# Fused pre-LN decoder layer in raw Bass (two WKV scans and a gated FFN), with the FFN of one batch overlapped with the attention of the next

A Trainium2 kernel in raw Bass, reviewed for correctness before it was run.

## The reference

~~~python
import numpy as np
import jax
import jax.numpy as jnp
def _softmax(x, axis=-1):
    return jax.nn.softmax(x, axis=axis)
def _gelu(x):
    return jax.nn.gelu(x, approximate=True)
def _silu(x):
    return jax.nn.silu(x)
def _sigmoid(x):
    return jax.nn.sigmoid(x)
def _layernorm(x, axis=-1, eps=1e-05):
    m = jnp.mean(x, axis=axis, keepdims=True)
    v = jnp.var(x, axis=axis, keepdims=True)
    return (x - m) / jnp.sqrt(v + eps)
def _scatter_add(tgt, idx, src, axis=0):
    return tgt.at[idx].add(src)
def _segment_sum(src, seg, n):
    return jax.ops.segment_sum(src, seg, n)
kernel_name = 'mk_decoder_preln_d1_seqx_r4_e6a87b'
def setup_inputs(seed: int=0):
    np.random.seed(seed)
    _w = jnp.asarray
    def _rec_inputs():
        import jax
        import jax.numpy as jnp
        _rk = jax.random.key(seed)
        x = 0.0001212 + 1 * jax.random.normal(jax.random.fold_in(_rk, 1), (4, 512, 512), jnp.float32)
        _lenS = 512 - jax.random.randint(jax.random.fold_in(_rk, 7), (4,), 0, max(1, 512 // 4) + 1, jnp.int32)
        _lenS2 = 512 - jax.random.randint(jax.random.fold_in(_rk, 8), (4,), 0, max(1, 512 // 4) + 1, jnp.int32)
        _ctx_2048P = jax.random.normal(jax.random.fold_in(_rk, 11), (4, 16, 512), jnp.float32)
        _ctx_2048c = jax.random.dirichlet(jax.random.fold_in(_rk, 511), 0.3 * jnp.ones((16,), jnp.float32), (4, 512))
        _ctx_2048t = jnp.einsum('bsk,bkd->bsd', _ctx_2048c, _ctx_2048P)
        _ctx_2048t = _ctx_2048t * jax.lax.rsqrt(jnp.mean(jnp.square(_ctx_2048t)) + 1e-12) * 0.953939
        ctx_2048 = 0.000173663 + 1.0001 * (_ctx_2048t + 0.3 * jax.random.normal(jax.random.fold_in(_rk, 611), (4, 512, 512), jnp.float32))
        return (x, ctx_2048)
    x, ctx_2048 = _rec_inputs()
    def _L0_attn_setup():
        import jax, jax.numpy as jnp
        import numpy as np
        B, T, D = (4, 1024, 512)
        LAYER_ID, N_LAYERS = (0, 12)
        LN_EPS = 1e-05
        def _wkv(w, u, k, v):
            Bb, Tt, Dd = k.shape
            neg_ew = -jnp.exp(w)
            def step(carry, kv):
                aa, bb, pp = carry
                kt, vt = kv
                qt = jnp.maximum(pp, kt + u)
                e1 = jnp.exp(pp - qt)
                e2 = jnp.exp(kt + u - qt)
                out = (e1 * aa + e2 * vt) / (e1 * bb + e2)
                pp_new = jnp.maximum(pp + neg_ew, kt)
                f1 = jnp.exp(pp - pp_new)
                f2 = jnp.exp(kt - pp_new)
                return ((f1 * aa + f2 * vt, f1 * bb + f2, pp_new), out)
            init = (jnp.zeros((Bb, Dd), k.dtype), jnp.zeros((Bb, Dd), k.dtype), jnp.full((Bb, Dd), -1e+38, k.dtype))
            kT = jnp.swapaxes(k, 0, 1)
            vT = jnp.swapaxes(v, 0, 1)
            _, outT = jax.lax.scan(step, init, (kT, vT))
            return jnp.swapaxes(outT, 0, 1)
        key = jax.random.key(seed)
        ks = jax.random.split(key, 9)
        s = 0.02
        x = jax.random.normal(ks[0], (B, T, D), jnp.float32)
        Wk = jax.random.normal(ks[1], (D, D), jnp.float32) * s
        Wv = jax.random.normal(ks[2], (D, D), jnp.float32) * s
        Wr = jax.random.normal(ks[3], (D, D), jnp.float32) * s
        Wo = jax.random.normal(ks[4], (D, D), jnp.float32) * s
        tm_k = jax.random.uniform(ks[5], (1, 1, D), jnp.float32)
        tm_v = jax.random.uniform(ks[6], (1, 1, D), jnp.float32)
        tm_r = jax.random.uniform(ks[7], (1, 1, D), jnp.float32)
        ratio_0_to_1 = LAYER_ID / max(N_LAYERS - 1, 1)
        ratio_1_to_almost_0 = 1.0 - LAYER_ID / N_LAYERS
        i = jnp.arange(D, dtype=jnp.float32)
        time_decay = -5.0 + 8.0 * (i / (D - 1)) ** (0.7 + 1.3 * ratio_0_to_1)
        zigzag = (jnp.arange(D) % 3 - 1).astype(jnp.float32) * ratio_1_to_almost_0
        time_first = jnp.full((D,), jnp.log(jnp.float32(0.3))) + zigzag
        ln_g = jnp.ones((D,), jnp.float32)
        ln_b = jnp.zeros((D,), jnp.float32)
        return {'x': x, 'Wk': Wk, 'Wv': Wv, 'Wr': Wr, 'Wo': Wo, 'tm_k': tm_k, 'tm_v': tm_v, 'tm_r': tm_r, 'time_decay': time_decay, 'time_first': time_first, 'ln_g': ln_g, 'ln_b': ln_b}
    _L0_attn_all = _L0_attn_setup()
    _L0_attn_in = {k: v for k, v in _L0_attn_all.items() if k in ('Wk', 'Wv', 'Wr', 'Wo', 'tm_k', 'tm_v', 'tm_r', 'time_decay', 'time_first', 'ln_g', 'ln_b')}
    del _L0_attn_all
    def _L0_xattn_setup():
        import jax, jax.numpy as jnp
        import numpy as np
        B_DIM, T_DIM, C_DIM = (16, 256, 512)
        def _wkv(w, u, k, v):
            Bn, Tn, Cn = k.shape
            NEG_INF = jnp.float32(-1e+38)
            def step(carry, kv_t):
                p, q, o = carry
                kt, vt = kv_t
                no = jnp.maximum(o, u + kt)
                A = jnp.exp(o - no)
                E = jnp.exp(u + kt - no)
                y = (A * p + E * vt) / (A * q + E)
                no2 = jnp.maximum(w + o, kt)
                A2 = jnp.exp(w + o - no2)
                E2 = jnp.exp(kt - no2)
                return ((A2 * p + E2 * vt, A2 * q + E2, no2), y)
            init = (jnp.zeros((Bn, Cn), k.dtype), jnp.zeros((Bn, Cn), k.dtype), jnp.full((Bn, Cn), NEG_INF, k.dtype))
            kT = jnp.moveaxis(k, 1, 0)
            vT = jnp.moveaxis(v, 1, 0)
            _, yT = jax.lax.scan(step, init, (kT, vT))
            return jnp.moveaxis(yT, 0, 1)
        key = jax.random.key(seed)
        k1, k2, k3, k4 = jax.random.split(key, 4)
        w = -jnp.exp(jax.random.normal(k1, (C_DIM,), jnp.float32))
        u = jax.random.normal(k2, (C_DIM,), jnp.float32)
        k = jax.random.normal(k3, (B_DIM, T_DIM, C_DIM), jnp.float32)
        v = jax.random.normal(k4, (B_DIM, T_DIM, C_DIM), jnp.float32)
        return {'B': B_DIM, 'T': T_DIM, 'C': C_DIM, 'w': w, 'u': u, 'k': k, 'v': v}
    _L0_xattn_all = _L0_xattn_setup()
    _L0_xattn_in = {k: v for k, v in _L0_xattn_all.items() if k in ('w', 'u')}
    del _L0_xattn_all
    def _L0_ffn_setup():
        import jax, jax.numpy as jnp
        import numpy as np
        HIDDEN = 512
        INTER = 1408
        B, S = (2, 512)
        def _ternary(key, shape):
            return jax.random.randint(key, shape, -1, 2).astype(jnp.float32)
        key = jax.random.key(seed)
        ks = jax.random.split(key, 7)
        x = jax.random.normal(ks[0], (B, S, HIDDEN), dtype=jnp.float32)
        gate_w = _ternary(ks[1], (INTER, HIDDEN))
        up_w = _ternary(ks[2], (INTER, HIDDEN))
        down_w = _ternary(ks[3], (HIDDEN, INTER))
        gate_s = jax.random.uniform(ks[4], (INTER,), minval=0.01, maxval=0.1, dtype=jnp.float32)
        up_s = jax.random.uniform(ks[5], (INTER,), minval=0.01, maxval=0.1, dtype=jnp.float32)
        down_s = jax.random.uniform(ks[6], (HIDDEN,), minval=0.01, maxval=0.1, dtype=jnp.float32)
        return {'x': x, 'gate_w': gate_w, 'up_w': up_w, 'down_w': down_w, 'gate_s': gate_s, 'up_s': up_s, 'down_s': down_s}
    _L0_ffn_all = _L0_ffn_setup()
    _L0_ffn_in = {k: v for k, v in _L0_ffn_all.items() if k in ('gate_w', 'up_w', 'down_w', 'gate_s', 'up_s', 'down_s')}
    del _L0_ffn_all
    return {'x': x, 'ctx_2048': ctx_2048, 'L0_attn_Wk': _L0_attn_in['Wk'], 'L0_attn_Wv': _L0_attn_in['Wv'], 'L0_attn_Wr': _L0_attn_in['Wr'], 'L0_attn_Wo': _L0_attn_in['Wo'], 'L0_attn_tm_k': _L0_attn_in['tm_k'], 'L0_attn_tm_v': _L0_attn_in['tm_v'], 'L0_attn_tm_r': _L0_attn_in['tm_r'], 'L0_attn_time_decay': _L0_attn_in['time_decay'], 'L0_attn_time_first': _L0_attn_in['time_first'], 'L0_attn_ln_g': _L0_attn_in['ln_g'], 'L0_attn_ln_b': _L0_attn_in['ln_b'], 'L0_xattn_w': _L0_xattn_in['w'], 'L0_xattn_u': _L0_xattn_in['u'], 'L0_ffn_gate_w': _L0_ffn_in['gate_w'], 'L0_ffn_up_w': _L0_ffn_in['up_w'], 'L0_ffn_down_w': _L0_ffn_in['down_w'], 'L0_ffn_gate_s': _L0_ffn_in['gate_s'], 'L0_ffn_up_s': _L0_ffn_in['up_s'], 'L0_ffn_down_s': _L0_ffn_in['down_s']}
def reference(x, ctx_2048, L0_attn_Wk, L0_attn_Wv, L0_attn_Wr, L0_attn_Wo, L0_attn_tm_k, L0_attn_tm_v, L0_attn_tm_r, L0_attn_time_decay, L0_attn_time_first, L0_attn_ln_g, L0_attn_ln_b, L0_xattn_w, L0_xattn_u, L0_ffn_gate_w, L0_ffn_up_w, L0_ffn_down_w, L0_ffn_gate_s, L0_ffn_up_s, L0_ffn_down_s):
    import jax
    import jax.numpy as jnp
    def _L0_attn_ref(x, Wk, Wv, Wr, Wo, tm_k, tm_v, tm_r, time_decay, time_first, ln_g, ln_b):
        import jax, jax.numpy as jnp
        import numpy as np
        B, T, D = (4, 1024, 512)
        LAYER_ID, N_LAYERS = (0, 12)
        LN_EPS = 1e-05
        def _wkv(w, u, k, v):
            Bb, Tt, Dd = k.shape
            neg_ew = -jnp.exp(w)
            def step(carry, kv):
                aa, bb, pp = carry
                kt, vt = kv
                qt = jnp.maximum(pp, kt + u)
                e1 = jnp.exp(pp - qt)
                e2 = jnp.exp(kt + u - qt)
                out = (e1 * aa + e2 * vt) / (e1 * bb + e2)
                pp_new = jnp.maximum(pp + neg_ew, kt)
                f1 = jnp.exp(pp - pp_new)
                f2 = jnp.exp(kt - pp_new)
                return ((f1 * aa + f2 * vt, f1 * bb + f2, pp_new), out)
            init = (jnp.zeros((Bb, Dd), k.dtype), jnp.zeros((Bb, Dd), k.dtype), jnp.full((Bb, Dd), -1e+38, k.dtype))
            kT = jnp.swapaxes(k, 0, 1)
            vT = jnp.swapaxes(v, 0, 1)
            _, outT = jax.lax.scan(step, init, (kT, vT))
            return jnp.swapaxes(outT, 0, 1)
        xs = jnp.pad(x, ((0, 0), (1, 0), (0, 0)))[:, :-1, :]
        xk = x * tm_k + xs * (1.0 - tm_k)
        xv = x * tm_v + xs * (1.0 - tm_v)
        xr = x * tm_r + xs * (1.0 - tm_r)
        k = jnp.einsum('btd,ed->bte', xk, Wk)
        v = jnp.einsum('btd,ed->bte', xv, Wv)
        r = jax.nn.sigmoid(jnp.einsum('btd,ed->bte', xr, Wr))
        wkv = _wkv(time_decay, time_first, k, v)
        mu = jnp.mean(wkv, axis=-1, keepdims=True)
        var = jnp.mean(jnp.square(wkv - mu), axis=-1, keepdims=True)
        ln = (wkv - mu) * jax.lax.rsqrt(var + LN_EPS) * ln_g + ln_b
        rwkv = r * ln
        return jnp.einsum('btd,ed->bte', rwkv, Wo)
    def _L0_xattn_ref(B, T, C, w, u, k, v):
        import jax, jax.numpy as jnp
        import numpy as np
        B_DIM, T_DIM, C_DIM = (16, 256, 512)
        def _wkv(w, u, k, v):
            Bn, Tn, Cn = k.shape
            NEG_INF = jnp.float32(-1e+38)
            def step(carry, kv_t):
                p, q, o = carry
                kt, vt = kv_t
                no = jnp.maximum(o, u + kt)
                A = jnp.exp(o - no)
                E = jnp.exp(u + kt - no)
                y = (A * p + E * vt) / (A * q + E)
                no2 = jnp.maximum(w + o, kt)
                A2 = jnp.exp(w + o - no2)
                E2 = jnp.exp(kt - no2)
                return ((A2 * p + E2 * vt, A2 * q + E2, no2), y)
            init = (jnp.zeros((Bn, Cn), k.dtype), jnp.zeros((Bn, Cn), k.dtype), jnp.full((Bn, Cn), NEG_INF, k.dtype))
            kT = jnp.moveaxis(k, 1, 0)
            vT = jnp.moveaxis(v, 1, 0)
            _, yT = jax.lax.scan(step, init, (kT, vT))
            return jnp.moveaxis(yT, 0, 1)
        return _wkv(w, u, k, v)
    def _L0_ffn_ref(x, gate_w, up_w, down_w, gate_s, up_s, down_s):
        import jax, jax.numpy as jnp
        import numpy as np
        HIDDEN = 512
        INTER = 1408
        B, S = (2, 512)
        def _ternary(key, shape):
            return jax.random.randint(key, shape, -1, 2).astype(jnp.float32)
        b, s, h = x.shape
        xf = x.reshape(b * s, h)
        g = jnp.einsum('th,ih->ti', xf, gate_w) * gate_s
        u = jnp.einsum('th,ih->ti', xf, up_w) * up_s
        hdn = jax.nn.silu(g) * u
        out = jnp.einsum('ti,hi->th', hdn, down_w) * down_s
        return out.reshape(b, s, -1)
    x = x + _L0_attn_ref(_layernorm(x, axis=-1), L0_attn_Wk, L0_attn_Wv, L0_attn_Wr, L0_attn_Wo, L0_attn_tm_k, L0_attn_tm_v, L0_attn_tm_r, L0_attn_time_decay, L0_attn_time_first, L0_attn_ln_g, L0_attn_ln_b)
    x = x + _L0_xattn_ref(4, 512, 512, L0_xattn_w, L0_xattn_u, _layernorm(x, axis=-1), ctx_2048)
    x = x + _L0_ffn_ref(_layernorm(x, axis=-1), L0_ffn_gate_w, L0_ffn_up_w, L0_ffn_down_w, L0_ffn_gate_s, L0_ffn_up_s, L0_ffn_down_s)
    return x
_drawn_inputs = setup_inputs
def setup_inputs(seed=0):
    import zlib
    import numpy as np
    out = dict(_drawn_inputs(seed))
    spreads = {'L0_attn_ln_g': (1.0, 0.2), 'L0_attn_ln_b': (0.0, 0.364)}
    factors = {'L0_attn_time_decay': 200.0, 'L0_attn_time_first': 200.0}
    for name, (base, spread) in spreads.items():
        noise = np.random.default_rng([zlib.crc32(name.encode()), seed]).standard_normal(out[name].shape)
        drawn = base * np.exp(spread * noise) if base else spread * noise
        out[name] = jnp.asarray(drawn.astype(out[name].dtype))
    for name, factor in factors.items():
        out[name] = (out[name] * factor).astype(out[name].dtype)
    return out
~~~

## The kernel

A first version; none has passed the check yet.

The kernel runs the whole layer for four batches on one core: RWKV time-mix attention, a WKV cross block, and a ternary gated FFN. Each recurrence becomes a `tensor_tensor_scan` along time with channels on partitions. Batch 0's attention is peeled; a hardware loop over batches 1 to 3 interleaves FFN units of batch b-1 between attention steps of batch b, and the last FFN is a tail. Each semaphore records its increments per batch, so `need(eng, s, b, k)` can wait for `b * per + k` without resets.

~~~python
from contextlib import ExitStack
import concourse.bass as bass
from concourse import mybir
F32 = mybir.dt.float32
ALU = mybir.AluOpType
ACT = mybir.ActivationFunctionType
P = 128
EPS = 1e-5
LN2 = 0.6931471805599453
DEN_SHIFT = 31
EXP_SET = "natural_log_exp_and_others"
SILU_SET = "silu_and_others"
TM_K, TM_V, TM_R, DECAY, FIRST, LN_G, LN_B, XW, XU = range(9)
N_VEC = 9
def decoder_layer(nc, x, ctx_t, wk_t, wv_t, wr_t, wo_t, vecs_in, gate_t, up_t, down_t, ffn_scales, down_s, out):
    B, T, D = x.shape
    I = gate_t.shape[1]
    C = D // P
    TB = T // P
    NI = I // P
    HALF = T // 2
    HB = HALF // P
    NU = 2 * NI
    NB = 4
    USE_LN1, USE_R, USE_KV = 0, C, 2 * C
    USE_LN2, USE_BACK = 4 * C, 4 * C + TB
    USE_WO = USE_BACK + C
    USE_LN3 = USE_WO + TB
    USE_Y = USE_LN3 + C
    USE_LN4 = USE_Y + TB
    USES = USE_LN4 + C
    assert C == TB == NB and USES % NB == 0
    ctx = ExitStack()
    with ctx:
        def sb(name, *shape, dt=F32):
            return ctx.enter_context(nc.sbuf_tensor("t_" + name, [P, *shape], dt))
        wk, wv, wr, wo = (sb(n, C, D) for n in ("wk", "wv", "wr", "wo"))
        gate, up = sb("gate", C, I), sb("up", C, I)
        down = sb("down", NI, D)
        vecs = sb("vecs", N_VEC, C)
        fsc = sb("fsc", 2, NI)
        dsb = sb("dsb", D)
        ident = sb("ident", P)
        ramp = sb("ramp", T)
        mhalf = sb("mhalf", TB)
        den_bias = sb("den_bias", 1)
        ew, nw = sb("ew", C), sb("nw", C)
        half_g, half_b = sb("half_g", C), sb("half_b", C)
        neg_wp, bonus = sb("neg_wp", C), sb("bonus", C)
        keep, s_old, c_new = sb("keep", C), sb("s_old", C), sb("c_new", C)
        xres = sb("xres", TB, D)
        xf = sb("xf", TB, D)
        z = sb("z", TB, D)
        zt = sb("zt", C, T + 1)
        mixk = sb("mixk", C, T)
        mixv = sb("mixv", C, T)
        tanh_r = sb("tanh_r", C, T)
        z4 = sb("z4", C, T)
        slot = sb("slot", 2, 4, T)
        pmax = sb("pmax", T + 1)
        gap = sb("gap", T)
        inp = sb("inp", T)
        num_st, den_st = sb("num_st", T + 1), sb("den_st", T + 1)
        silu, h = sb("silu", 2, HALF), sb("h", 2, HALF)
        otile = sb("otile", 2, D)
        stats = sb("stats", TB, 6)
        mv = sb("mv", TB, 2)
        veps, rstd, nmr = sb("veps", TB), sb("rstd", TB), sb("nmr", TB)
        scrap = sb("scrap", 2)
        ctxt = mixv
        wkv = zt
        bank = [ctx.enter_context(nc.psum_tensor(f"bank{j}", [P, T], F32)) for j in range(NB)]
        gu = [ctx.enter_context(nc.psum_tensor(f"gu{j}", [P, 2, HALF], F32)) for j in range(2)]
        dacc = [ctx.enter_context(nc.psum_tensor(f"dacc{j}", [P, D], F32)) for j in range(HB)]
        per = {}
        def sem(name, count):
            s = ctx.enter_context(nc.semaphore(name))
            per[s.name] = count
            return s
        x_in, ctx_in = sem("x_in", 16), sem("ctx_in", 16)
        filled = sem("filled", USES)
        stat_done, aggr_done = sem("stat_done", 4 * TB), sem("aggr_done", 4 * TB)
        veps_done, rstd_done = sem("veps_done", 4), sem("rstd_done", 4)
        nmr_done = sem("nmr_done", 1)
        z_done = sem("z_done", 3 * TB)
        zn_done = sem("zn_done", TB)
        zt_done = sem("zt_done", C)
        diff_done = sem("diff_done", C)
        mix_done = sem("mix_done", 3 * C)
        tanh_done = sem("tanh_done", C)
        pmax_done, gap_done = sem("pmax_done", C), sem("gap_done", C)
        newv_done = sem("newv_done", C)
        arg_done, exp_done = sem("arg_done", 4 * C), sem("exp_done", 4 * C)
        ks_done, xexp_done = sem("ks_done", C), sem("xexp_done", 2 * C)
        one_done = sem("one_done", C)
        inp_done = sem("inp_done", 2 * C)
        scan_done = sem("scan_done", 4 * C)
        part_done = sem("part_done", 4 * C)
        num_done, den_done = sem("num_done", 2 * C), sem("den_done", 2 * C)
        log_done, rec_done = sem("log_done", 2 * C), sem("rec_done", 2 * C)
        refine_done = sem("refine_done", 4 * C)
        wkv_done = sem("wkv_done", 2 * C)
        lnt_done, rw_done = sem("lnt_done", C), sem("rw_done", C)
        x1_done, xf_done = sem("x1_done", TB), sem("xf_done", TB)
        z4_done = sem("z4_done", C)
        gu_filled = [sem(f"gu_filled{j}", NU // 2) for j in range(2)]
        silu_done, h_done, downed = sem("silu_done", NU), sem("h_done", NU), sem("downed", NU)
        oscaled = sem("oscaled", TB)
        o_done = sem("o_done", TB)
        stored = [sem(f"stored{j}", 16 * TB // 2) for j in range(2)]
        vec_in, fsc_in = sem("vec_in", 0), sem("fsc_in", 0)
        w_in = {n: sem(f"{n}_in", 0) for n in ("wr", "wk", "wv", "wo", "gate", "up", "down")}
        ident_done, const_done, pre_act, pre_dve = (
            sem("ident_done", 0), sem("const_done", 0), sem("pre_act", 0), sem("pre_dve", 0))
        def need(eng, s, b, k):
            v = b * per[s.name] + k
            if isinstance(v, int) and v <= 0:
                return
            eng.wait_ge(s, v)
        def need_filled(eng, b, n):
            need(eng, filled, b, n + 1)
        READ = [(zt_done, c) for c in range(C)] + [(tanh_done, c) for c in range(C)]
        for c in range(C):
            READ += [(gap_done, c), (newv_done, c)]
        READ += [(s, c) for s in (zn_done, lnt_done, x1_done, ks_done, xf_done, z4_done) for c in range(C)]
        assert len(READ) == USES
        def need_drained(eng, b, n):
            s, c = READ[n - NB]
            need(eng, s, b if n >= NB else b - 1, c + 1)
        A_STEPS = ["ln1", "mix", "r"]
        A_STEPS += ["front0"]
        for c in range(C):
            A_STEPS += [f"front{c + 1}"] * (c + 1 < C) + [f"back{c}", f"fin{c}"]
        A_STEPS += ["ln2", "wo", "ln3", "xfront0"]
        for c in range(C):
            A_STEPS += [f"xfront{c + 1}"] * (c + 1 < C) + [f"xback{c}", f"xfin{c}"]
        A_STEPS += ["y", "ln4"]
        AHEAD = {"mix": 1, "front1": 1, "fin0": 2, "fin1": 2, "fin2": 2, "fin3": 2, "wo": 1, "ln3": 1,
                 "xfront0": 1, "xfin0": 2, "xfin1": 2, "xfin2": 2, "xfin3": 2, "y": 1}
        assert sum(AHEAD.values()) == NU, sum(AHEAD.values())
        F_STEPS = []
        for u in range(NU):
            F_STEPS += [f"unit{u}"]
            if u % NI == 0 and u:
                F_STEPS += [f"out{u // NI - 1}"]
        F_STEPS += ["last", "out1"]
        def overlapped():
            steps, f = [], 0
            left = list(F_STEPS)
            for s in A_STEPS:
                for _ in range(AHEAD.get(s, 0)):
                    steps.append(left.pop(0))
                    while left and not left[0].startswith("unit"):
                        steps.append(left.pop(0))
                steps.append(s)
            assert not left
            return steps
        ORDER_AF = overlapped()
        def run(eng, step):
            for s in A_STEPS:
                step(s, 0, None)
            with eng.Fori(1, B) as b:
                for s in ORDER_AF:
                    step(s, b, b - 1)
            for s in F_STEPS:
                step(s, None, B - 1)
        block = ctx.enter_context(nc.Block())
        @block.sync
        def _(sp):
            sp.dma_start(vecs[:, :, :], vecs_in.rearrange("p (n c) -> p n c", c=C)).then_inc(vec_in, 16)
            def load_x(b):
                need(sp, xf_done, b, 0)
                src = x[b, :, :] if isinstance(b, int) else x[bass.ds(b, 1), :, :].rearrange("a t d -> (a t) d")
                sp.dma_start(xres[:, :, :], src.rearrange("(n p) d -> p n d", p=P)).then_inc(x_in, 16)
            def load_ctx(b):
                need_filled(sp, b, USE_KV + 2 * C - 1)
                src = ctx_t[b, :, :] if isinstance(b, int) else ctx_t[bass.ds(b, 1), :, :].rearrange("a d t -> (a d) t")
                sp.dma_start(ctxt[:, :, :], src.rearrange("(c p) t -> p c t", p=P)).then_inc(ctx_in, 16)
            load_x(0)
            for name, tile, src in (("wr", wr, wr_t), ("wk", wk, wk_t), ("wv", wv, wv_t), ("wo", wo, wo_t)):
                sp.dma_start(tile[:, :, :], src.rearrange("(c p) e -> p c e", p=P)).then_inc(w_in[name], 16)
            sp.dma_start(fsc[:, :, :], ffn_scales.rearrange("p (n i) -> p n i", i=NI)).then_inc(fsc_in, 16)
            sp.dma_start(dsb[:, :], down_s.to_broadcast([P, D])).then_inc(fsc_in, 16)
            for name, tile, src in (("gate", gate, gate_t), ("up", up, up_t)):
                sp.dma_start(tile[:, :, :], src.rearrange("(c p) i -> p c i", p=P)).then_inc(w_in[name], 16)
            sp.dma_start(down[:, :, :], down_t.rearrange("(i p) e -> p i e", p=P)).then_inc(w_in["down"], 16)
            def step(s, b, f):
                if s == "ln1" and not (isinstance(b, int) and b == 0):
                    load_x(b)
                if s == "back3":
                    load_ctx(b)
                if s.startswith("out"):
                    for j in range(HB):
                        n = int(s[3:]) * HB + j
                        need(sp, o_done, f, n + 1)
                        dst = out[f, :, :] if isinstance(f, int) else out[bass.ds(f, 1), :, :].rearrange("a t d -> (a t) d")
                        sp.dma_start(dst[n * P:(n + 1) * P, :], otile[:, n % 2, :]).then_inc(stored[n % 2], 16)
            run(sp, step)
            for j in range(2):
                sp.wait_ge(stored[j], B * per[stored[j].name])
        @block.gpsimd
        def _(pool):
            pool.memset(ident[:, :], 0.0).then_inc(ident_done, 1)
            pool.wait_ge(ident_done, 1)
            pool.affine_select(out=ident[:, :], in_=ident[:, :], compare_op=ALU.not_equal, fill=1.0,
                               base=0, pattern=[[-1, P]], channel_multiplier=1).then_inc(ident_done, 1)
            pool.memset(mhalf[:, :], -0.5).then_inc(ident_done, 1)
            pool.wait_ge(ident_done, 3)
            def step(s, b, f):
                if s in ("ln1", "ln2", "ln3", "ln4"):
                    k = int(s[2:])
                    need(pool, veps_done, b, k)
                    pool.tensor_tensor(rstd[:, :], veps[:, :], mhalf[:, :], ALU.pow).then_inc(rstd_done, 1)
            run(pool, step)
        @block.tensor
        def _(pe):
            pe.wait_ge(ident_done, 2)
            def turn(b, use, tiles):
                for m in range(NB):
                    need_drained(pe, b, use + m)
                    for k in range(NB):
                        last = pe.transpose(bank[m][:, k * P:(k + 1) * P], tiles(m, k), ident[:, :])
                    last.then_inc(filled, 1)
            def project(b, n, w, c, src):
                need_drained(pe, b, n)
                for k in range(C):
                    last = pe.matmul(bank[n % NB][:, :], w[:, k, c * P:(c + 1) * P], src[:, k, :],
                                     start=(k == 0), stop=(k == C - 1))
                last.then_inc(filled, 1)
            def down_unit(u, f):
                hf, i = divmod(u, NI)
                need(pe, h_done, f, u + 1)
                if i == 0:
                    need(pe, oscaled, f, hf * HB)
                for j in range(HB):
                    last = pe.matmul(dacc[j][:, :], h[:, u % 2, j * P:(j + 1) * P], down[:, i, :],
                                     start=(i == 0), stop=(i == NI - 1))
                last.then_inc(downed, 1)
            def step(s, b, f):
                first = isinstance(b, int) and b == 0
                if s == "ln1":
                    need(pe, z_done, b, TB)
                    turn(b, USE_LN1, lambda m, k: z[:, k, m * P:(m + 1) * P])
                elif s == "r":
                    if first:
                        pe.wait_ge(w_in["wr"], 16)
                    need(pe, mix_done, b, 3 * C)
                    for c in range(C):
                        project(b, USE_R + c, wr, c, z)
                elif s.startswith("front"):
                    c = int(s[5:])
                    if first and c == 0:
                        pe.wait_ge(w_in["wk"], 16)
                    project(b, USE_KV + 2 * c, wk, c, mixk)
                    if first and c == 0:
                        pe.wait_ge(w_in["wv"], 16)
                    project(b, USE_KV + 2 * c + 1, wv, c, mixv)
                elif s == "ln2":
                    need(pe, wkv_done, b, C)
                    turn(b, USE_LN2, lambda m, k: wkv[:, k, 1 + m * P:1 + (m + 1) * P])
                    need(pe, zn_done, b, TB)
                    turn(b, USE_BACK, lambda m, k: z[:, k, m * P:(m + 1) * P])
                elif s == "wo":
                    if first:
                        pe.wait_ge(w_in["wo"], 16)
                    need(pe, rw_done, b, C)
                    for m in range(TB):
                        need_drained(pe, b, USE_WO + m)
                        for k in range(C):
                            last = pe.matmul(bank[m][:, :], mixk[:, k, m * P:(m + 1) * P], wo[:, k, :],
                                             start=(k == 0), stop=(k == C - 1))
                        last.then_inc(filled, 1)
                elif s == "ln3":
                    need(pe, z_done, b, 2 * TB)
                    turn(b, USE_LN3, lambda m, k: z[:, k, m * P:(m + 1) * P])
                elif s == "y":
                    need(pe, wkv_done, b, 2 * C)
                    turn(b, USE_Y, lambda m, k: wkv[:, k, 1 + m * P:1 + (m + 1) * P])
                elif s == "ln4":
                    need(pe, z_done, b, 3 * TB)
                    turn(b, USE_LN4, lambda m, k: z[:, k, m * P:(m + 1) * P])
                elif s.startswith("unit"):
                    u = int(s[4:])
                    hf, i = divmod(u, NI)
                    if u == 0:
                        need(pe, z4_done, f, C)
                        pe.wait_ge(w_in["gate"], 16)
                        pe.wait_ge(w_in["up"], 16)
                        pe.wait_ge(w_in["down"], 16)
                    if u >= 2:
                        need(pe, h_done, f, u - 1)
                    for side, w in enumerate((gate, up)):
                        for k in range(C):
                            last = pe.matmul(gu[u % 2][:, side, :], w[:, k, i * P:(i + 1) * P],
                                             z4[:, k, hf * HALF:(hf + 1) * HALF], start=(k == 0), stop=(k == C - 1))
                    last.then_inc(gu_filled[u % 2], 1)
                    if u:
                        down_unit(u - 1, f)
                elif s == "last":
                    down_unit(NU - 1, f)
            run(pe, step)
        @block.scalar
        def _(act):
            act.preload_act_table_set(EXP_SET)
            act.wait_ge(vec_in, 16)
            act.wait_ge(const_done, 1)
            act.activation(ew[:, :], vecs[:, DECAY, :], ACT.Exp).then_inc(pre_act, 1)
            act.wait_ge(pre_dve, 1)
            act.activation(keep[:, :], keep[:, :], ACT.Exp).then_inc(pre_act, 1)
            act.activation(s_old[:, :], s_old[:, :], ACT.Exp, scale=-1.0).then_inc(pre_act, 1)
            act.wait_ge(fsc_in, 32)
            def step(s, b, f):
                if s == "ln1":
                    for c in range(C):
                        need_filled(act, b, USE_LN1 + c)
                        act.activation(zt[:, c, 1:], bank[c][:, :], ACT.Copy).then_inc(zt_done, 1)
                elif s == "r":
                    act.preload_act_table_set(SILU_SET)
                    for c in range(C):
                        need_filled(act, b, USE_R + c)
                        act.activation(tanh_r[:, c, :], bank[c][:, :], ACT.Tanh, scale=0.5).then_inc(tanh_done, 1)
                elif s.startswith("front"):
                    c = int(s[5:])
                    act.preload_act_table_set(EXP_SET)
                    for m, sign in enumerate((-1.0, 1.0, 1.0, -1.0)):
                        need(act, arg_done, b, 4 * c + m + 1)
                        act.activation(slot[:, c % 2, m, :], slot[:, c % 2, m, :], ACT.Exp, scale=sign).then_inc(exp_done, 1)
                elif s.startswith("back"):
                    c = int(s[4:])
                    act.preload_act_table_set(EXP_SET)
                    need(act, den_done, b, c + 1)
                    act.activation(slot[:, c % 2, 1, :], slot[:, c % 2, 0, :], ACT.Ln, scale=2.0 ** -DEN_SHIFT).then_inc(log_done, 1)
                    need(act, log_done, b, c + 1)
                    act.activation(slot[:, c % 2, 1, :], slot[:, c % 2, 1, :], ACT.Exp, scale=-1.0,
                                   bias=den_bias[:, :]).then_inc(rec_done, 1)
                elif s == "ln2":
                    need(act, nmr_done, b, 1)
                    for t in range(TB):
                        need_filled(act, b, USE_LN2 + t)
                        act.activation(z[:, t, :], bank[t][:, :], ACT.Identity, scale=rstd[:, t:t + 1],
                                       bias=nmr[:, t:t + 1]).then_inc(zn_done, 1)
                    for c in range(C):
                        need_filled(act, b, USE_BACK + c)
                        act.activation(mixk[:, c, :], bank[c][:, :], ACT.Identity, scale=half_g[:, c:c + 1],
                                       bias=half_b[:, c:c + 1]).then_inc(lnt_done, 1)
                elif s.startswith("xfront"):
                    c = int(s[6:])
                    act.preload_act_table_set(EXP_SET)
                    need(act, ks_done, b, c + 1)
                    act.activation(slot[:, c % 2, 1, 1:], slot[:, c % 2, 0, 1:], ACT.Exp, bias=c_new[:, c:c + 1]).then_inc(xexp_done, 1)
                    act.activation(slot[:, c % 2, 0, :], slot[:, c % 2, 0, :], ACT.Exp).then_inc(xexp_done, 1)
                elif s.startswith("xback"):
                    c = int(s[5:])
                    act.preload_act_table_set(EXP_SET)
                    need(act, den_done, b, C + c + 1)
                    act.activation(slot[:, c % 2, 1, :], slot[:, c % 2, 3, :], ACT.Ln).then_inc(log_done, 1)
                    need(act, log_done, b, C + c + 1)
                    act.activation(slot[:, c % 2, 1, :], slot[:, c % 2, 1, :], ACT.Exp, scale=-1.0).then_inc(rec_done, 1)
                elif s == "ln4":
                    for c in range(C):
                        need_filled(act, b, USE_LN4 + c)
                        act.activation(z4[:, c, :], bank[c][:, :], ACT.Copy).then_inc(z4_done, 1)
                elif s.startswith("unit"):
                    u = int(s[4:])
                    act.preload_act_table_set(SILU_SET)
                    need(act, gu_filled[u % 2], f, u // 2 + 1)
                    act.activation(silu[:, u % 2, :], gu[u % 2][:, 0, :], ACT.Silu,
                                   scale=fsc[:, 0, u % NI:u % NI + 1]).then_inc(silu_done, 1)
            run(act, step)
        @block.vector
        def _(dve):
            dve.memset(zt[:, :, 0:1], 0.0)
            dve.memset(pmax[:, 0:1], -1e38)
            dve.memset(num_st[:, 0:1], 0.0)
            dve.memset(den_st[:, 0:1], 0.0)
            dve.memset(scrap[:, :], 0.0)
            dve.memset(gap[:, :], 1.0)
            dve.memset(den_bias[:, :], -DEN_SHIFT * LN2).then_inc(const_done, 1)
            dve.wait_ge(const_done, 1)
            dve.tensor_tensor_scan(ramp[:, :], gap[:, :], gap[:, :], -1.0, ALU.add, ALU.mult).then_inc(const_done, 1)
            dve.wait_ge(vec_in, 16)
            dve.tensor_scalar(neg_wp[:, :], vecs[:, XW, :], 0.0, -1.0, ALU.max, ALU.mult).then_inc(const_done, 1)
            dve.tensor_scalar(keep[:, :], vecs[:, XW, :], 0.0, None, ALU.min).then_inc(const_done, 1)
            dve.wait_ge(const_done, 4)
            dve.tensor_tensor(bonus[:, :], vecs[:, XU, :], neg_wp[:, :], ALU.subtract).then_inc(const_done, 1)
            dve.wait_ge(const_done, 5)
            dve.tensor_scalar(c_new[:, :], bonus[:, :], 0.0, None, ALU.min)
            dve.tensor_scalar(half_g[:, :], vecs[:, LN_G, :], 0.5, None, ALU.mult)
            dve.tensor_scalar(half_b[:, :], vecs[:, LN_B, :], 0.5, None, ALU.mult)
            dve.tensor_scalar(s_old[:, :], bonus[:, :], 0.0, None, ALU.max).then_inc(pre_dve, 1)
            dve.wait_ge(pre_act, 3)
            dve.tensor_scalar(nw[:, :], ew[:, :], -1.0, None, ALU.mult).then_inc(const_done, 1)
            dve.wait_ge(const_done, 6)
            dve.wait_ge(fsc_in, 32)
            def normalise_stats(b, k, tile, ready):
                for t in range(TB):
                    ready(t)
                    dve.bn_stats(stats[:, t, :], tile(t)).then_inc(stat_done, 1)
                need(dve, stat_done, b, (k + 1) * TB)
                dve.memset(scrap[:, 0:1], 0.0)
                for t in range(TB):
                    dve.bn_aggr(mv[:, t, :], stats[:, t, :]).then_inc(aggr_done, 1)
                need(dve, aggr_done, b, (k + 1) * TB)
                dve.tensor_scalar(veps[:, :], mv[:, :, 1], EPS, None, ALU.add).then_inc(veps_done, 1)
                need(dve, rstd_done, b, k + 1)
            def normalise(b, k, src):
                for t in range(TB):
                    dve.tensor_scalar(z[:, t, :], src[:, t, :], mv[:, t, 0:1], rstd[:, t:t + 1],
                                      ALU.subtract, ALU.mult).then_inc(z_done, 1)
            def refine(b, c, r, num, den):
                sl = slot[:, c % 2]
                need(dve, rec_done, b, r + 1)
                dve.tensor_tensor(sl[:, den, :], sl[:, den, :], sl[:, 1, :], ALU.mult).then_inc(refine_done, 1)
                dve.tensor_tensor(sl[:, num, :], sl[:, num, :], sl[:, 1, :], ALU.mult).then_inc(refine_done, 1)
                need(dve, refine_done, b, 2 * r + 2)
                dve.scalar_tensor_tensor(out=wkv[:, c, 1:], in0=sl[:, den, :], scalar=2.0, in1=sl[:, num, :],
                                         op0=ALU.subtract, op1=ALU.mult, reverse0=True).then_inc(wkv_done, 1)
            def step(s, b, f):
                if s == "ln1":
                    need(dve, x_in, b, 16)
                    normalise_stats(b, 0, lambda t: xres[:, t, :], lambda t: None)
                    need_filled(dve, b - 1, USE_LN4 + C - 1)
                    normalise(b, 0, xres)
                elif s == "mix":
                    need(dve, zt_done, b, C)
                    for c in range(C):
                        dve.tensor_tensor(gap[:, :], zt[:, c, 1:], zt[:, c, 0:T], ALU.subtract).then_inc(diff_done, 1)
                        need(dve, diff_done, b, c + 1)
                        for tm, dst in ((TM_R, z), (TM_K, mixk), (TM_V, mixv)):
                            dve.scalar_tensor_tensor(out=dst[:, c, :], in0=gap[:, :], scalar=vecs[:, tm, c:c + 1],
                                                     in1=zt[:, c, 0:T], op0=ALU.mult, op1=ALU.add).then_inc(mix_done, 1)
                elif s.startswith("front"):
                    c = int(s[5:])
                    sl = slot[:, c % 2]
                    kb, k = bank[(USE_KV + 2 * c) % NB], USE_KV + 2 * c
                    need_filled(dve, b, k)
                    dve.tensor_tensor_scan(pmax[:, 1:], nw[:, c:c + 1].to_broadcast([P, T]), kb[:, :], -1e38,
                                           ALU.add, ALU.max).then_inc(pmax_done, 1)
                    need(dve, pmax_done, b, c + 1)
                    dve.tensor_tensor(gap[:, :], pmax[:, 0:T], kb[:, :], ALU.subtract).then_inc(gap_done, 1)
                    need(dve, gap_done, b, c + 1)
                    first = vecs[:, FIRST, c:c + 1]
                    dve.tensor_scalar(sl[:, 0, :], gap[:, :], nw[:, c:c + 1], 0.0, ALU.add, ALU.max).then_inc(arg_done, 1)
                    dve.tensor_scalar(sl[:, 1, :], gap[:, :], ew[:, c:c + 1], None, ALU.min).then_inc(arg_done, 1)
                    dve.tensor_scalar(sl[:, 2, :], gap[:, :], first, 0.0, ALU.subtract, ALU.min).then_inc(arg_done, 1)
                    dve.tensor_scalar(sl[:, 3, :], gap[:, :], first, 0.0, ALU.subtract, ALU.max).then_inc(arg_done, 1)
                elif s.startswith("back"):
                    c = int(s[4:])
                    sl = slot[:, c % 2]
                    n = USE_KV + 2 * c + 1
                    vb = bank[n % NB]
                    need_filled(dve, b, n)
                    need(dve, exp_done, b, 4 * c + 1)
                    dve.tensor_tensor(inp[:, :], sl[:, 0, :], vb[:, :], ALU.mult).then_inc(inp_done, 1)
                    need(dve, exp_done, b, 4 * c + 2)
                    dve.tensor_tensor_scan(den_st[:, 1:], sl[:, 1, :], sl[:, 0, :], 0.0, ALU.mult, ALU.add).then_inc(scan_done, 1)
                    need(dve, inp_done, b, c + 1)
                    dve.tensor_tensor_scan(num_st[:, 1:], sl[:, 1, :], inp[:, :], 0.0, ALU.mult, ALU.add).then_inc(scan_done, 1)
                    need(dve, exp_done, b, 4 * c + 4)
                    dve.tensor_tensor(inp[:, :], sl[:, 3, :], vb[:, :], ALU.mult).then_inc(newv_done, 1)
                    need(dve, scan_done, b, 2 * c + 2)
                    dve.tensor_tensor(sl[:, 0, :], sl[:, 2, :], den_st[:, 0:T], ALU.mult).then_inc(part_done, 1)
                    dve.tensor_tensor(sl[:, 2, :], sl[:, 2, :], num_st[:, 0:T], ALU.mult).then_inc(part_done, 1)
                    need(dve, part_done, b, 2 * c + 1)
                    dve.tensor_tensor(sl[:, 0, :], sl[:, 0, :], sl[:, 3, :], ALU.add).then_inc(den_done, 1)
                    need(dve, part_done, b, 2 * c + 2)
                    need(dve, newv_done, b, c + 1)
                    dve.tensor_tensor(sl[:, 2, :], sl[:, 2, :], inp[:, :], ALU.add).then_inc(num_done, 1)
                elif s.startswith("fin"):
                    c = int(s[3:])
                    need(dve, num_done, b, c + 1)
                    refine(b, c, c, 2, 0)
                elif s == "ln2":
                    normalise_stats(b, 1, lambda t: bank[t][:, :], lambda t: need_filled(dve, b, USE_LN2 + t))
                    dve.scalar_tensor_tensor(out=nmr[:, :], in0=mv[:, :, 0], scalar=-1.0, in1=rstd[:, :],
                                             op0=ALU.mult, op1=ALU.mult).then_inc(nmr_done, 1)
                    for c in range(C):
                        need(dve, lnt_done, b, c + 1)
                        dve.scalar_tensor_tensor(out=mixk[:, c, :], in0=tanh_r[:, c, :], scalar=1.0, in1=mixk[:, c, :],
                                                 op0=ALU.add, op1=ALU.mult).then_inc(rw_done, 1)
                elif s == "wo":
                    for t in range(TB):
                        need_filled(dve, b, USE_WO + t)
                        dve.tensor_tensor(xres[:, t, :], bank[t][:, :], xres[:, t, :], ALU.add).then_inc(x1_done, 1)
                elif s == "ln3":
                    normalise_stats(b, 2, lambda t: xres[:, t, :], lambda t: need(dve, x1_done, b, t + 1))
                    normalise(b, 2, xres)
                elif s.startswith("xfront"):
                    c = int(s[6:])
                    n = USE_LN3 + c
                    need_filled(dve, b, n)
                    dve.memset(slot[:, c % 2, 1, 0:1], 1.0).then_inc(one_done, 1)
                    dve.scalar_tensor_tensor(out=slot[:, c % 2, 0, :], in0=ramp[:, :], scalar=neg_wp[:, c:c + 1],
                                             in1=bank[n % NB][:, :], op0=ALU.mult, op1=ALU.add).then_inc(ks_done, 1)
                elif s.startswith("xback"):
                    c = int(s[5:])
                    sl = slot[:, c % 2]
                    if c == 0:
                        need(dve, ctx_in, b, 16)
                    v = ctxt[:, c, :]
                    decay = keep[:, c:c + 1].to_broadcast([P, T])
                    need(dve, xexp_done, b, 2 * c + 2)
                    dve.tensor_tensor(inp[:, :], sl[:, 0, :], v, ALU.mult).then_inc(inp_done, 1)
                    dve.tensor_tensor_scan(den_st[:, 1:], decay, sl[:, 0, :], 0.0, ALU.mult, ALU.add).then_inc(scan_done, 1)
                    need(dve, inp_done, b, C + c + 1)
                    dve.tensor_tensor_scan(num_st[:, 1:], decay, inp[:, :], 0.0, ALU.mult, ALU.add).then_inc(scan_done, 1)
                    need(dve, one_done, b, c + 1)
                    dve.tensor_tensor(sl[:, 2, :], sl[:, 1, :], v, ALU.mult).then_inc(part_done, 1)
                    need(dve, scan_done, b, 2 * C + 2 * c + 2)
                    dve.scalar_tensor_tensor(out=sl[:, 3, :], in0=den_st[:, 0:T], scalar=s_old[:, c:c + 1],
                                             in1=sl[:, 1, :], op0=ALU.mult, op1=ALU.add).then_inc(den_done, 1)
                    need(dve, part_done, b, 2 * C + c + 1)
                    dve.scalar_tensor_tensor(out=sl[:, 2, :], in0=num_st[:, 0:T], scalar=s_old[:, c:c + 1],
                                             in1=sl[:, 2, :], op0=ALU.mult, op1=ALU.add).then_inc(num_done, 1)
                elif s.startswith("xfin"):
                    c = int(s[4:])
                    need(dve, num_done, b, C + c + 1)
                    refine(b, c, C + c, 2, 3)
                elif s == "y":
                    for t in range(TB):
                        need_filled(dve, b, USE_Y + t)
                        dve.tensor_tensor(xf[:, t, :], bank[t][:, :], xres[:, t, :], ALU.add).then_inc(xf_done, 1)
                elif s == "ln4":
                    normalise_stats(b, 3, lambda t: xf[:, t, :], lambda t: need(dve, xf_done, b, t + 1))
                    normalise(b, 3, xf)
                elif s.startswith("unit"):
                    u = int(s[4:])
                    need(dve, silu_done, f, u + 1)
                    if u >= 2:
                        need(dve, downed, f, u - 1)
                    dve.scalar_tensor_tensor(out=h[:, u % 2, :], in0=gu[u % 2][:, 1, :],
                                             scalar=fsc[:, 1, u % NI:u % NI + 1], in1=silu[:, u % 2, :],
                                             op0=ALU.mult, op1=ALU.mult).then_inc(h_done, 1)
                elif s.startswith("out"):
                    hf = int(s[3:])
                    need(dve, downed, f, (hf + 1) * NI)
                    for j in range(HB):
                        n = hf * HB + j
                        need(dve, stored[n % 2], f, 16 * (n // 2))
                        dve.tensor_tensor(otile[:, n % 2, :], dacc[j][:, :], dsb[:, :], ALU.mult).then_inc(oscaled, 1)
                        need(dve, oscaled, f, n + 1)
                        dve.tensor_tensor(otile[:, n % 2, :], otile[:, n % 2, :], xf[:, n, :], ALU.add).then_inc(o_done, 1)
            run(dve, step)
def kernel(**inputs):
    import numpy as _np
    import concourse.bacc as _bacc
    from concourse import mybir as _mybir
    from concourse.bass_utils import run_bass_kernel_spmd as _run
    def columns(v):
        return _np.asarray(v).reshape(-1, P).T
    def turned(w):
        return _np.ascontiguousarray(_np.asarray(w).T)
    arrays = {
        "x": _np.ascontiguousarray(inputs["x"]),
        "ctx_t": _np.ascontiguousarray(_np.asarray(inputs["ctx_2048"]).transpose(0, 2, 1)),
        "wk_t": turned(inputs["L0_attn_Wk"]),
        "wv_t": turned(inputs["L0_attn_Wv"]),
        "wr_t": turned(inputs["L0_attn_Wr"]),
        "wo_t": turned(inputs["L0_attn_Wo"]),
        "vecs": _np.ascontiguousarray(_np.concatenate([columns(inputs[n]) for n in (
            "L0_attn_tm_k", "L0_attn_tm_v", "L0_attn_tm_r", "L0_attn_time_decay", "L0_attn_time_first",
            "L0_attn_ln_g", "L0_attn_ln_b", "L0_xattn_w", "L0_xattn_u")], axis=1)),
        "gate_t": turned(inputs["L0_ffn_gate_w"]),
        "up_t": turned(inputs["L0_ffn_up_w"]),
        "down_t": turned(inputs["L0_ffn_down_w"]),
        "ffn_scales": _np.ascontiguousarray(_np.concatenate(
            [columns(inputs["L0_ffn_gate_s"]), columns(inputs["L0_ffn_up_s"])], axis=1)),
        "down_s": _np.ascontiguousarray(_np.asarray(inputs["L0_ffn_down_s"]).reshape(1, -1)),
    }
    nc = _bacc.Bacc("TRN2", target_bir_lowering=False, num_devices=1)
    args = [nc.dram_tensor("in_" + n, a.shape, _mybir.dt.from_np(a.dtype), kind="ExternalInput").ap() for n, a in arrays.items()]
    out = nc.dram_tensor("out", arrays["x"].shape, _mybir.dt.float32, kind="ExternalOutput").ap()
    decoder_layer(nc, *args, out)
    r = _run(nc, [{"in_" + n: a for n, a in arrays.items()}], core_ids=[0])
    return r.results[0]["out"]
~~~

## The check

The check is the build for the chip, then a run in the instruction-level simulator with its race detector on. The run must end, and the outputs must be finite and agree with the reference within bounds. The ways it can end:

A. it passes
B. a data race: two accesses to the same memory (SBUF, PSUM or DRAM) that nothing orders, a PSUM bank conflict among them
C. a semaphore race: a wait that different increments can meet, or an increment or clear that is not ordered with a wait and can change what the wait sees
D. deadlock or hang: instructions wait on each other for ever, whether the build finds the cycle, the simulator stops, or the run times out
E. NaN or inf turns up in an output or on the way
F. wrong values: finite, but they differ from the reference by more than the check allows
G. a read of memory that was never written or still holds another tile's data, or an access out of bounds
H. the build refuses the kernel: no space, an operand or instruction that the hardware rules do not allow, or a check of the builder such as low-precision accumulation
I. the chip stops the program with an error

## The review, before the run

**Space.** The four `bank` tensors, two `gu` and two `dacc` fill exactly eight PSUM banks. SBUF comes to about 206,000 bytes per partition, against roughly 212,990 usable by the Trainium skill's SBUF page. About 58 semaphores are used.

**PSUM ring.** Use n goes to `bank[n % NB]`. `READ` has 40 entries, matching `USES`, and `need_drained` waits for the reader of use n-4.
- The k bank is freed by `gap_done` and the v bank by `newv_done`; each is the last read of its bank.
- In `ln2` DVE reads for `bn_stats`, and ACT reads only after `nmr_done`, so the two do not collide.
- In `gu`, ACT reads side 0 and DVE reads side 1 only after `silu_done`. The second `start` clears bits over a finished group, not data.
- `dacc` is rewritten only after `oscaled`.

**Reused SBUF.**
- `zt`/`wkv`: ACT's next write waits for LN1 `filled`, which follows PE's Y transposes.
- `mixv`/`ctxt`: the DMA waits for the last v projection.
- `z`, `mixk`, `z4`, `xf` and `xres` are ordered through `filled` or `xf_done`.
- `slot` parity is safe because `front{c+2}` follows `fin{c}`, which waits for `rec_done`, and writes `slot` only after its own waits on `pmax_done` and `gap_done`.
- `otile` waits for `stored`, with one DMA in flight per semaphore.

**Numerics.**
- `ew` is exp of up to 600, so it becomes inf and `nw` becomes -inf. They are used only as `gap + nw` followed by max 0, as `min(gap, ew)`, and inside the max scan. No inf minus inf occurs, and the reference holds the same infinity.
- f1 without the decay, `exp(min(gap, ew))`, matches the reference.
- The `DEN_SHIFT` scale and bias cancel, and the Newton step is correct.
- The cross block has w < 0, so `neg_wp` is 0 and `keep` is exp(w). The first step gives v.

**Unconfirmed.** Pool `pow` and Tanh inside the SiLU table set are not confirmed by the code.

**Schedule.** `AHEAD` sums to 22. `out0` follows `unit11`, where PE runs `down_unit(10)`, so `downed` reaches 11 in time. All engines walk one step list, and no order cycle was found.

**Per-batch counts.** `need` is correct from batch 1 onward only if the declared count equals the increments really issued.
- `filled`: 40.
- `z_done`: 3·TB.
- `mix_done`: 3·C.
- `inp_done`: 2·C.
- `scan_done`: two in `back` and two in `xback`, 4·C.
- `den_done`, `num_done`, `log_done`, `rec_done`, `wkv_done`: 2·C each.
- `refine_done`: 4·C.
- `oscaled`: TB.
- `gu_filled`: 11 each.

All of these agree.

`part_done` does not. It is declared `part_done = sem("part_done", 4 * C)`, which is 16.
- `back` increments it twice per c (`sl[:, 0, :]` and `sl[:, 2, :]`), giving 8.
- `xback` increments it once per c: only `dve.tensor_tensor(sl[:, 2, :], sl[:, 1, :], v, ALU.mult).then_inc(part_done, 1)`, giving 4. The neighbouring `scalar_tensor_tensor` instructions increment `den_done` and `num_done` instead.
- A batch therefore issues 12.

In batch 0 the base is zero. The waits are 1 to 8 in `back` and `2 * C + c + 1`, 9 to 12, in `xback`, and all are met.

In batch 1, `back0` executes `need(dve, part_done, b, 2 * c + 1)`, a wait for 16 + 1 = 17. The semaphore holds 12 from batch 0 plus the 2 just issued, so 14. Only DVE increments `part_done`, and DVE is the engine waiting, so 17 is never reached.

ACT then stops at `back0` for `den_done`. PE may finish the gate and up matmuls of units 2 and 3, but it stalls once it needs a DVE result. SP never receives `o_done` for `out0`. The run cannot end. The count should be `3 * C`.

The place that deserves the least trust is the declared count of `part_done`. Nothing in batch 0 appears to fail before it. The remaining doubt is an earlier builder refusal, or a simulator objection to the inf in `ew`.

A 1%, B 2%, C 1%, D 89%, E 3%, F 1%, G 1%, H 2%, I 0%.

Forecast: D

## The result

The version produced NaN or inf.

~~~text
NonfiniteError: dt.float32@t_vecs_set+12:[[36, 128], [1, 4]]_acted has 217 nonfinite elements, 42.3828125%
~~~

## The repair

A later version passed the same check. Against the failing version:

~~~diff
--- before.py
+++ after.py
@@ -95,7 +95,7 @@
         one_done = sem("one_done", C)
         inp_done = sem("inp_done", 2 * C)
         scan_done = sem("scan_done", 4 * C)
-        part_done = sem("part_done", 4 * C)
+        part_done = sem("part_done", 3 * C)
         num_done, den_done = sem("num_done", 2 * C), sem("den_done", 2 * C)
         log_done, rec_done = sem("log_done", 2 * C), sem("rec_done", 2 * C)
         refine_done = sem("refine_done", 4 * C)
@@ -303,9 +303,8 @@
         def _(act):
             act.preload_act_table_set(EXP_SET)
             act.wait_ge(vec_in, 16)
-            act.wait_ge(const_done, 1)
-            act.activation(ew[:, :], vecs[:, DECAY, :], ACT.Exp).then_inc(pre_act, 1)
             act.wait_ge(pre_dve, 1)
+            act.activation(ew[:, :], ew[:, :], ACT.Exp).then_inc(pre_act, 1)
             act.activation(keep[:, :], keep[:, :], ACT.Exp).then_inc(pre_act, 1)
             act.activation(s_old[:, :], s_old[:, :], ACT.Exp, scale=-1.0).then_inc(pre_act, 1)
             act.wait_ge(fsc_in, 32)
@@ -348,7 +347,7 @@
                     act.preload_act_table_set(EXP_SET)
                     need(act, ks_done, b, c + 1)
                     act.activation(slot[:, c % 2, 1, 1:], slot[:, c % 2, 0, 1:], ACT.Exp, bias=c_new[:, c:c + 1]).then_inc(xexp_done, 1)
-                    act.activation(slot[:, c % 2, 0, :], slot[:, c % 2, 0, :], ACT.Exp).then_inc(xexp_done, 1)
+                    act.activation(slot[:, c % 2, 3, :], slot[:, c % 2, 0, :], ACT.Exp).then_inc(xexp_done, 1)
                 elif s.startswith("xback"):
                     c = int(s[5:])
                     act.preload_act_table_set(EXP_SET)
@@ -384,6 +383,7 @@
             dve.wait_ge(const_done, 4)
             dve.tensor_tensor(bonus[:, :], vecs[:, XU, :], neg_wp[:, :], ALU.subtract).then_inc(const_done, 1)
             dve.wait_ge(const_done, 5)
+            dve.tensor_scalar(ew[:, :], vecs[:, DECAY, :], 88.0, None, ALU.min)
             dve.tensor_scalar(c_new[:, :], bonus[:, :], 0.0, None, ALU.min)
             dve.tensor_scalar(half_g[:, :], vecs[:, LN_G, :], 0.5, None, ALU.mult)
             dve.tensor_scalar(half_b[:, :], vecs[:, LN_B, :], 0.5, None, ALU.mult)
@@ -424,10 +424,13 @@
                 elif s == "mix":
                     need(dve, zt_done, b, C)
                     for c in range(C):
-                        dve.tensor_tensor(gap[:, :], zt[:, c, 1:], zt[:, c, 0:T], ALU.subtract).then_inc(diff_done, 1)
+                        step_up = slot[:, c % 2, 0, :]
+                        if c >= 2:
+                            need(dve, mix_done, b, 3 * (c - 1))
+                        dve.tensor_tensor(step_up, zt[:, c, 1:], zt[:, c, 0:T], ALU.subtract).then_inc(diff_done, 1)
                         need(dve, diff_done, b, c + 1)
                         for tm, dst in ((TM_R, z), (TM_K, mixk), (TM_V, mixv)):
-                            dve.scalar_tensor_tensor(out=dst[:, c, :], in0=gap[:, :], scalar=vecs[:, tm, c:c + 1],
+                            dve.scalar_tensor_tensor(out=dst[:, c, :], in0=step_up, scalar=vecs[:, tm, c:c + 1],
                                                      in1=zt[:, c, 0:T], op0=ALU.mult, op1=ALU.add).then_inc(mix_done, 1)
                 elif s.startswith("front"):
                     c = int(s[5:])
@@ -457,7 +460,7 @@
                     need(dve, inp_done, b, c + 1)
                     dve.tensor_tensor_scan(num_st[:, 1:], sl[:, 1, :], inp[:, :], 0.0, ALU.mult, ALU.add).then_inc(scan_done, 1)
                     need(dve, exp_done, b, 4 * c + 4)
-                    dve.tensor_tensor(inp[:, :], sl[:, 3, :], vb[:, :], ALU.mult).then_inc(newv_done, 1)
+                    dve.tensor_tensor(gap[:, :], sl[:, 3, :], vb[:, :], ALU.mult).then_inc(newv_done, 1)
                     need(dve, scan_done, b, 2 * c + 2)
                     dve.tensor_tensor(sl[:, 0, :], sl[:, 2, :], den_st[:, 0:T], ALU.mult).then_inc(part_done, 1)
                     dve.tensor_tensor(sl[:, 2, :], sl[:, 2, :], num_st[:, 0:T], ALU.mult).then_inc(part_done, 1)
@@ -465,7 +468,7 @@
                     dve.tensor_tensor(sl[:, 0, :], sl[:, 0, :], sl[:, 3, :], ALU.add).then_inc(den_done, 1)
                     need(dve, part_done, b, 2 * c + 2)
                     need(dve, newv_done, b, c + 1)
-                    dve.tensor_tensor(sl[:, 2, :], sl[:, 2, :], inp[:, :], ALU.add).then_inc(num_done, 1)
+                    dve.tensor_tensor(sl[:, 2, :], sl[:, 2, :], gap[:, :], ALU.add).then_inc(num_done, 1)
                 elif s.startswith("fin"):
                     c = int(s[3:])
                     need(dve, num_done, b, c + 1)
@@ -500,8 +503,8 @@
                     v = ctxt[:, c, :]
                     decay = keep[:, c:c + 1].to_broadcast([P, T])
                     need(dve, xexp_done, b, 2 * c + 2)
-                    dve.tensor_tensor(inp[:, :], sl[:, 0, :], v, ALU.mult).then_inc(inp_done, 1)
-                    dve.tensor_tensor_scan(den_st[:, 1:], decay, sl[:, 0, :], 0.0, ALU.mult, ALU.add).then_inc(scan_done, 1)
+                    dve.tensor_tensor(inp[:, :], sl[:, 3, :], v, ALU.mult).then_inc(inp_done, 1)
+                    dve.tensor_tensor_scan(den_st[:, 1:], decay, sl[:, 3, :], 0.0, ALU.mult, ALU.add).then_inc(scan_done, 1)
                     need(dve, inp_done, b, C + c + 1)
                     dve.tensor_tensor_scan(num_st[:, 1:], decay, inp[:, :], 0.0, ALU.mult, ALU.add).then_inc(scan_done, 1)
                     need(dve, one_done, b, c + 1)
@@ -517,6 +520,8 @@
                     need(dve, num_done, b, C + c + 1)
                     refine(b, c, C + c, 2, 3)
                 elif s == "y":
+                    if f is not None:
+                        need(dve, o_done, f, TB)
                     for t in range(TB):
                         need_filled(dve, b, USE_Y + t)
                         dve.tensor_tensor(xf[:, t, :], bank[t][:, :], xres[:, t, :], ALU.add).then_inc(xf_done, 1)
~~~

## Which parts matter

Each of these was run through the same check:

- only the part of the repair at lines 306 to 351 (from `act.wait_ge(const_done, 1)`) of the failing version: read memory that it had not written, or went out of bounds ("RuntimeError: Attempt to read data for sbuf tensor t_ew (id: 20) accessed memory that's uninitialized")
- the repair without its part at lines 98 to 98 (from `part_done = sem("part_done", 4 * C)`) of the failing version: deadlocked ("DeadlockException: Deadlock detected! / simulate(): machine quiescent with 45 timeline(s) still parked — deadlock: /   core 0 I-1455: parked on SemWait { wait: SyncWait { sync_type: semaphore, id: 126, ant_name: Some("den_done"), wait_mode: sem_ge_reg, wait_value: None, wait_reg: Some("Activation_tmp_1452") }, receive_overhead_ns: 8 }")
- the repair without its part at lines 387 to 387 (from `dve.tensor_scalar(c_new[:, :], bonus[:, :], 0.0, None, ALU.min)`) of the failing version: read memory that it had not written, or went out of bounds ("RuntimeError: Attempt to read data for sbuf tensor t_ew (id: 20) accessed memory that's uninitialized")
- the repair without its part at lines 427 to 460 (from `dve.tensor_tensor(gap[:, :], zt[:, c, 1:], zt[:, c, 0:T], ALU.subtract`) of the failing version: failed with a data race ("RaceCondition: Single-core race (core 0) / WRITE(t_gap) without proper synchronization with prior op READ(t_gap) which is DVE instruction #35, but this WRITE is only synchronized with DVE instructions through #32. / Prior Instruction I-1815 : DVE TensorScalarPtr out=[dt.float32@t_mixv_set:[[2048, 128], [1, 512]]] in=[dt.float32@t_gap_set:[[512, 128], [1, 512]], dt.float32@t_vecs_set+4:[[36, 128], [1, 1]], dt.float32@t_zt_set:[[2052, 128], [1, 512]]] op0=AluOpType.mult reverse0=False op1=AluOpType.add reverse1=False apply_transpose=False is_tensor_scalar_")
- the repair without its part at lines 468 to 468 (from `dve.tensor_tensor(sl[:, 2, :], sl[:, 2, :], inp[:, :], ALU.add).then_i`) of the failing version: gave wrong values ("output 0 (4, 512, 512): relative error 2.281e-02 (under 2e-2 is asked for); farthest at (3, 1, 50): 4.475419044494629 for 2.720999002456665")
- the repair without its part at lines 503 to 520 (from `dve.tensor_tensor(inp[:, :], sl[:, 0, :], v, ALU.mult).then_inc(inp_do`) of the failing version: produced NaN or inf ("NonfiniteError: dt.float32@t_slot_set+1536:[[4096, 128], [1, 512]]_acted has 15770 nan elements, 24.0631103515625%")

## Why

The fault is in the prelude on ACT, before any layer step:

`act.activation(ew[:, :], vecs[:, DECAY, :], ACT.Exp).then_inc(pre_act, 1)`

`vecs` holds 9 x 4 = 36 floats per partition. `DECAY` is row 3, so its block starts at 3 x 4 = 12. That is the `t_vecs_set+12:[[36, 128], [1, 4]]` of the message, a block of 128 x 4 = 512 values.

The reference draws `time_decay` as -5 + 8 (i/511)^0.7, since `LAYER_ID` is 0, and `setup_inputs` multiplies it by 200. It therefore runs from -1000 to 600. The fp32 exponential overflows above about 88.72. The scaled value passes that when (i/511)^0.7 > 0.6804, which is i > 294.8. Channels 295 to 511 overflow. That is 217 channels, and 217/512 = 42.3828125%, exactly the tool's figures.

The infinity itself is the failure. The simulator stops at the activation that produces it, so nothing after the prelude decides the result.

Two changes remove it. DVE writes `dve.tensor_scalar(ew[:, :], vecs[:, DECAY, :], 88.0, None, ALU.min)`. ACT then takes its exponential in place after `act.wait_ge(pre_dve, 1)`. The ACT part does not work without the DVE line: with only the ACT part, or with everything except the DVE line, the run reads `t_ew` uninitialized. The DVE line alone was not run; by the code, the old activation would still read `vecs` and overflow. The runs that keep both and drop a different part all end on other errors, so the first message is gone.

This is a cure. exp(88) is about 1.65e38. Even the first scan step, -1e38 - 1.65e38 = -2.65e38, stays finite in fp32. Against gaps of ordinary size a decay that large still loses every `max`, and `min(gap, ew)` still returns `gap`, so by the code the result is the one infinity would give.

The remaining hunks concern other places, all later in the program:

- `part_done` declared as `4 * C`: a batch issues 8 in `back` and 4 in `xback`, so 12 and not 16. Without that line the run deadlocks with ACT parked on `den_done`. In `back0` of batch 1, DVE first adds two to `part_done`, reaching 14, then waits for 17, and only afterwards would increment `den_done`.
- `gap` in `mix`: without that part a race is reported. Counting DVE instructions in the partly repaired code, the first subtract is #32 and its three readers are #33 to #35. The next subtract overwrites `gap` having waited only through #32.
- The `inp` to `gap` change in `back` and the slot 0 to slot 3 change in the cross block are paired edits. The runs without line 468 and without lines 503 to 520 (which also drops the `y` wait) leave half of a pair, so their wrong values and NaN show the halves belong together, not what the original pair did.

In the original, `newv` overwrites `inp` without waiting for the scan that reads it, the second cross-block `Exp` overwrites the slot the first one reads, and `y` overwrites `xf` without waiting for the last output adds. These look like races of the same kind as `gap`, but no run isolates them.

Also unsettled is whether the clamp with only the `part_done` and `mix` changes would pass (not run).

## On a chip

By the code, the infinity would probably do no harm on a chip: it is only negated, added to finite or -1e38 values, and passed to `max` or `min`, and the reference forms the same infinity. Nothing shown confirms how the engines carry it, or that ScalarE's `Exp` table returns inf on overflow, so the objection shown is the checker's alone.

## The review in hindsight

The review saw the value and dismissed it: "`ew` is exp of up to 600, so it becomes inf and `nw` becomes -inf." It then reasoned that "No inf minus inf occurs, and the reference holds the same infinity." That checks whether the final output stays finite. It assumed, without grounds, that a non-finite intermediate would be let through, and left it as a remaining doubt with 3%. The factor of 200 in `setup_inputs` against fp32's limit near 88.72 was enough to place a certain infinity at the first `Exp` on ACT.

The forecast fault was real. Dropping only the `part_done` repair gives a deadlock with ACT parked on `den_done`, as the review described. But it lies in batch 1, and the forecast needed everything earlier to be clean.

"Nothing in batch 0 appears to fail before it" was wrong. The `gap` overwrite in `mix` is a race on the second channel block of batch 0, and the infinity comes earlier still, in the prelude. `gap` was missing from the list of reused buffers. A wait on `diff_done` orders the write before its readers, not those readers before the next write.

The review also passed `xf` as ordered "through `filled` or `xf_done`", where neither orders the output adds before the `y` writes.

## What to carry to other kernels

Work out the range of every exponential's input from the actual draws, scaling factors included, and treat an fp32 overflow as a failure in itself even when later `min` and `max` would absorb it. Clamp before the exponential where the clamp can be shown not to change the result, and leave room for the sums that follow. When a scratch buffer is rewritten in a loop on one engine, look for a wait that covers its last reader, not only its writer. After finding one certain fault late in a program, keep checking the instructions that run before it.
